# A change to a kernel

A Trainium2 kernel in raw Bass. Each change is traced through the code before it is run; then its result is given, and at the end why.

## The inputs

The reference program's inputs, by name, type and shape:

~~~text
x: float32 [16, 64, 256]
ctx_2048: float32 [16, 64, 256]
g_xattn: float32 [1]
g_ffn: float32 [1]
L0_xattn_gamma: float32 []
L0_ffn_w_gate: float32 [1024, 256]
L0_ffn_w_up: float32 [1024, 256]
L0_ffn_w_down: float32 [256, 1024]
L0_ffn_ln_weight: float32 [1024]
~~~

## The kernel

This version passes the check below. Parts that the changes do not touch are left out, as marked.

~~~python
import concourse.bass as bass
from concourse import mybir
from contextlib import ExitStack
F32 = mybir.dt.float32
BF16 = mybir.dt.bfloat16
ALU = mybir.AluOpType
ACT = mybir.ActivationFunctionType
AX = mybir.AxisListType
P = 128
UNITS, ROWS, COLS = 16, 64, 256
HEADS, DH = 8, 8
INNER = 1024
TILES = UNITS * ROWS // P
KC = COLS // P
IC = INNER // P
BUFS = 4
LN_EPS, CLIP_EPS, RMS_EPS = 1e-5, 1e-5, 1e-6
QMAX = 127.0
ROUND = 1.5 * 2.0 ** 23
SHIFT_ROW = 96
TWO_ONES = 1.0 + 0x3F80 / 2.0 ** 23
LEAD = 5
ITERS = UNITS // BUFS
DMA = 16
FREE = 2
FREE1 = 1
def high_half(ap):
    return ap.bitcast(BF16).rearrange("p (n two) -> p n two", two=2)[:, :, 1]
def build(nc, xh_d, kh_d, vt_d, xtok_d, gx_d, gf_d, gamma_d, wg_d, wu_d, wd_d, lnw_d, scr_q, scr_k, scr_o, scr_i, out_d):
    ctx = ExitStack()
    with ctx:
        def sb(name, shape, dt):
            return ctx.enter_context(nc.sbuf_tensor(name, shape, dt))
        def ps(name, shape, dt):
            return ctx.enter_context(nc.psum_tensor(name, shape, dt))
        def sem(name):
            return ctx.enter_context(nc.semaphore(name))
        FREE_N = HEADS * COLS
        HALF = FREE_N // 2
# ... lines 40 to 48 left out
        vt = sb("vt", [P, KC, UNITS * ROWS], F32)
        vw = sb("vw", [P, 2, KC, HEADS, 32], F32)
        pr = sb("pr", [P, 8, KC, COLS], F32)
        mx = sb("mx", [P, 2, 2 * HEADS], F32)
        mp = sb("mp", [2 * HEADS, 2, P], BF16)
        osb = sb("osb", [P, 2, COLS], F32)
# ... lines 55 to 65 left out
        ones = sb("ones", [P, P], F32)
        gates = sb("gates", [P, 3], F32)
        tg = sb("tg", [P, 2], F32)
        cx = sb("cx", [P, 1], F32)
        x1 = sb("x1", [P, TILES, COLS], F32)
        wf = sb("wf", [P, 3, 2 * INNER], F32)
        wt = sb("wt", [P, 3, 2 * INNER], BF16)
# ... lines 73 to 75 left out
        wsum = sb("wsum", [P, 3], F32)
        wmean = sb("wmean", [P, 3], F32)
        winv = sb("winv", [P, 3], F32)
        lnw = sb("lnw", [P, INNER], F32)
        cd = sb("cd", [P, 1], F32)
# ... lines 81 to 103 left out
        s2 = [ps(f"s2_{n}", [P, 2, 512], F32) for n in range(2)]
        mb = [ps(f"mb_{n}", [P, 512], F32) for n in range(2)]
        mtb = ps("mtb", [P, 512], F32)
        ob = ps("ob", [P, 2, COLS], F32)
        xtp = mb[0][:, 0:128].bitcast(BF16).rearrange("p (c n) -> p c n", c=KC)
        op_ = mb[1][:, 0:COLS]
        htp = mtb[:, :].bitcast(BF16).rearrange("p (c n) -> p c n", c=IC)
        xh_in = [sem(f"xh_in{n}") for n in range(2)]
        kh_in = [sem(f"kh_in{n}") for n in range(2)]
        vt_in = sem("vt_in"); gate_in = sem("gate_in")
        xtok_in = sem("xtok_in"); lnw_in = sem("lnw_in")
        w_in = [sem(f"w_in{n}") for n in range(3)]
        pool_step = sem("pool_step"); q_clear = sem("q_clear"); k_clear = sem("k_clear")
# ... lines 117 to 123 left out
        stack_in = [sem(f"stack_in{n}") for n in range(BUFS)]
        shift_in = [sem(f"shift_in{n}") for n in range(BUFS)]
        max_scored = sem("max_scored"); max_taken = sem("max_taken")
        max_turned = sem("max_turned"); max_cast = sem("max_cast"); max_cut = sem("max_cut")
        scored = sem("scored"); exp_done = sem("exp_done"); v_filled = sem("v_filled")
        pv_done = sem("pv_done"); o_copied = sem("o_copied")
        sums_out = sem("sums_out"); osb_free = sem("osb_free")
        shipped = [sem(f"shipped{n}") for n in range(2)]
        den_inv = sem("den_inv"); den_gated = sem("den_gated")
        inv_out = [sem(f"inv_out{n}") for n in range(2)]; inv_in = [sem(f"inv_in{n}") for n in range(2)]
        att_done = sem("att_done"); finished = sem("finished")
        tanhed = sem("tanhed"); gated = sem("gated")
        w_abs = sem("w_abs"); w_summed = sem("w_summed"); w_stat = sem("w_stat"); w_step = sem("w_step")
        w_ready = sem("w_ready")
# ... lines 138 to 146 left out
        passed = [sem(f"passed{n}") for n in range(4)]
        block = ctx.enter_context(nc.Block())
        STACK0 = [2 * DMA] * BUFS
        SHIFT = 2 * DMA
        STACK = 3 * DMA
        @block.sync
        def _(sp):
            for par in range(2):
                sp.sem_inc(o_out[par], DMA)
            for h in range(2):
                half = slice(h * HALF, (h + 1) * HALF)
                sp.dma_start(qf[:, half], xh_d[:, half]).then_inc(xh_in[h], DMA)
                sp.dma_start(kf[:, half], kh_d[:, half]).then_inc(kh_in[h], DMA)
            for n, g in enumerate((gx_d, gf_d, gamma_d)):
                sp.dma_start(gates[:, n:n + 1], g.rearrange("(a n) -> a n", a=1).to_broadcast((P, 1))).then_inc(gate_in, DMA)
            sp.dma_start(vt[:, :, :], vt_d.rearrange("(c p) n -> p c n", p=P)).then_inc(vt_in, DMA)
            sp.dma_start(wf[:, 0, :].rearrange("p (c n) -> p c n", c=KC), wg_d.rearrange("(c p) n -> p c n", p=P)).then_inc(w_in[0], DMA)
            sp.dma_start(wf[:, 1, :].rearrange("p (c n) -> p c n", c=KC), wu_d.rearrange("(c p) n -> p c n", p=P)).then_inc(w_in[1], DMA)
            sp.dma_start(wf[:, 2, :].rearrange("p (c n) -> p c n", c=IC), wd_d.rearrange("(c p) n -> p c n", p=P)).then_inc(w_in[2], DMA)
            def part_to_dram(scr, at, src, n, h):
                half = slice(h * HALF, (h + 1) * HALF)
                sp.dma_start(scr[:, at, :, half], src[:, n, half]).then_inc(parts_out[h], DMA)
            def parts_to_dram(h):
                for n, done in enumerate((k1_cast, k2_cast, k3_done)):
                    sp.wait_ge(done, h + 1)
                    part_to_dram(scr_k, n, kp, n, h)
                    if n < 2:
                        part_to_dram(scr_k, n + 3, kp, n, h)
                for n, done in enumerate((q1_cast, q2_cast, q3_done)):
                    sp.wait_ge(done, h + 1)
                    part_to_dram(scr_q, n, qp, n, h)
            def load_stack(unit, k, lo, n_cols, arrived):
                src = scr_q[bass.ds(unit, 1), :, :, lo:lo + n_cols].rearrange("o n d c -> (o n d) c")
                sp.dma_start(qs[0:9 * DH, k, lo:lo + n_cols],
                             bass.AP(src.tensor, src.offset, [[0, 3], [FREE_N, 3 * DH], [1, n_cols]])).then_inc(arrived, DMA)
                src = scr_k[bass.ds(unit, 1), :, :, lo:lo + n_cols].rearrange("o n d c -> (o n d) c")
                sp.dma_start(ks[0:9 * DH, k, lo:lo + n_cols],
                             bass.AP(src.tensor, src.offset, [[DH * FREE_N, 3], [FREE_N, 3 * DH], [1, n_cols]])).then_inc(arrived, DMA)
            parts_to_dram(0)
            sp.wait_ge(q_clear, 1)
            sp.wait_ge(k_clear, 1)
            sp.wait_ge(parts_out[0], 8 * DMA)
            load_stack(0, 0, 0, HALF, first_in)
            parts_to_dram(1)
            sp.wait_ge(parts_out[1], 8 * DMA)
            load_stack(0, 0, HALF, HALF, stack_in[0])
            for unit in range(1, BUFS):
                load_stack(unit, unit, 0, FREE_N, stack_in[unit])
            def next_stack(i, k):
                sp.wait_ge(scored, i * 16 + 4 * (k + 1))
                sp.sem_inc(passed[3], 1)
                sp.dma_start(qs[SHIFT_ROW:SHIFT_ROW + 2, k, :], zrow[:, :]).then_inc(stack_in[k], DMA)
                load_stack(i * BUFS + (k + BUFS), k, 0, FREE_N, stack_in[k])
            def shift_rows(i, k):
                buf = k % BUFS
                sp.wait_ge(max_cut, i * BUFS + (k + 1))
                for n in range(2):
                    row = qs[SHIFT_ROW + n:SHIFT_ROW + n + 1, buf, :].rearrange("o (h q) -> o h q", q=P)
                    sp.dma_start(row, mp[:, n, :]).then_inc(shift_in[buf], DMA)
            shift_rows(0, 0)
            shift_rows(0, 1)
            sp.dma_start(x1[:, :, :], xtok_d.rearrange("(t p) n -> p t n", p=P)).then_inc(xtok_in, DMA)
            sp.dma_start(lnw[:, :], lnw_d.rearrange("(a n) -> a n", a=1).to_broadcast((P, INNER))).then_inc(lnw_in, DMA)
            def inv_to_dram(i, m):
                sp.wait_ge(den_gated, i * 2 + (m + 1))
                sp.sem_inc(passed[3], 1)
                sp.dma_start(scr_i[bass.ds(i * 2 + m, 1)].rearrange("o p n -> (o p) n"),
                             inv[:, bass.ds(i * 2 + m, 1), :].rearrange("p o n -> p (o n)")).then_inc(inv_out[m % 2], DMA)
            def inv_by_token(i, m):
                par = m % 2
                sp.wait_ge(att_done, i * 2 + (m - 1 + FREE))
                sp.sem_inc(passed[3], 1)
                sp.wait_ge(inv_out[par], i * DMA + (m // 2 + 1) * DMA)
                sp.sem_inc(passed[3], 1)
                src = scr_i[bass.ds(i * 2 + m, 1)].rearrange("o p n -> (o p) n")
                src = bass.AP(src.tensor, src.offset, [[COLS, 2 * HEADS], [0, DH], [1, COLS]])
                sp.dma_start(invt[:, par, :], src).then_inc(inv_in[par], DMA)
            def turn(i, k, first, last):
                if not last:
                    next_stack(i, k)
                if k == 0 and not first:
                    inv_by_token(i, -2)
                if not last or k + 2 < BUFS:
                    shift_rows(i, k + 2)
                if k == 1 and not first:
                    inv_to_dram(i, -1)
                if k == 2 and not first:
                    inv_by_token(i, -1)
                if k == 3:
                    inv_to_dram(i, 0)
            for k in range(BUFS):
                turn(0, k, True, False)
            with sp.Fori(1, ITERS - 1) as i:
                for k in range(BUFS):
                    turn(i, k, False, False)
            for k in range(BUFS):
                turn(ITERS - 1, k, False, True)
            inv_by_token(ITERS - 1, 0)
            inv_to_dram(ITERS - 1, 1)
            inv_by_token(ITERS - 1, 1)
            out_v = out_d.rearrange("(t p) n -> t p n", p=P)
            with sp.Fori(0, TILES // 2) as i:
                for par in range(2):
                    sp.wait_ge(o_ready, i * 2 + (par + 1 + FREE1))
                    sp.sem_inc(passed[3], 1)
                    sp.dma_start(out_v[bass.ds(i * 2 + par, 1)].rearrange("o p n -> (o p) n"), ot[:, par, :]).then_inc(o_out[par], DMA)
            for par in range(2):
                sp.wait_ge(o_out[par], (TILES // 2 + 1) * DMA)
        @block.gpsimd
        def _(pool):
            pool.sem_inc(att_done, FREE)
            steps = [0]
            def step(ins):
                steps[0] += 1
                ins.then_inc(pool_step, 1)
                pool.wait_ge(pool_step, steps[0])
            step(nc.gpsimd.memset(mhalf[:, :], -0.5))
            nc.gpsimd.memset(ks[64:P, :, :].bitcast(F32), 0.0).then_inc(k_clear, 1)
            pool.wait_ge(k_clear, 1)
            for h in range(2):
                pool.wait_ge(var_eps, h + 1)
                nc.gpsimd.tensor_tensor(rs[:, 4 * h:4 * h + 4], ve[:, 4 * h:4 * h + 4], mhalf[:, 0:4], ALU.pow).then_inc(rstd, 1)
                half = slice(h * HALF, (h + 1) * HALF)
                pool.wait_ge(rk_done, h + 1)
                nc.gpsimd.tensor_tensor(kp[:, 2, half], rk[:, half], high_half(rk[:, half]), ALU.subtract).then_inc(k3_done, 1)
            step(nc.gpsimd.memset(zrow[:, :].bitcast(F32), 0.0))
            nc.gpsimd.memset(ks[SHIFT_ROW:SHIFT_ROW + 2, :, :].bitcast(F32), TWO_ONES).then_inc(consts, 1)
            pool.wait_ge(consts, 1)
            step(nc.gpsimd.memset(ones[:, :], 1.0))
# ... lines 276 to 280 left out
            for buf in range(2):
                for a in range(2):
                    step(nc.gpsimd.memset(vw[:, buf, :, 4 * a:4 * a + 4, 16 * a + 8:16 * a + 16], 1.0))
            pool.wait_ge(vt_in, DMA)
            def fill_values(unit, buf):
                for c in range(KC):
                    for a in range(2):
                        dst = vw[:, buf, c, 4 * a:4 * a + 4, 16 * a:16 * a + 8]
                        src = vt[:, c, bass.ds(unit * ROWS, ROWS)].rearrange("p (g a d) -> p g a d", a=2, d=DH)[:, :, a, :]
                        nc.gpsimd.tensor_copy(dst, src).then_inc(v_filled, 1)
            for unit in range(2):
                fill_values(unit, unit)
            for n in range(3):
                w, wr = wf[:, n, :], wt[:, n, :]
                pool.wait_ge(w_stat, 3)
                nc.gpsimd.tensor_scalar(w, w, winv[:, n:n + 1], ROUND, ALU.mult, ALU.add).then_inc(w_step, 1)
                pool.wait_ge(w_step, 2 * n + 1)
                nc.gpsimd.tensor_scalar(w, w, -ROUND, 1.0, ALU.add, ALU.mult).then_inc(w_step, 1)
                pool.wait_ge(w_step, 2 * n + 2)
                nc.gpsimd.tensor_scalar(wr, w, 1.0, -1.0, ALU.min, ALU.max).then_inc(w_ready, 1)
            def ship(i, k):
                r, tile, unit = k % 2, i * 2 + k // 2, i * BUFS + k
                pool.wait_ge(o_copied, i * BUFS + (k + 1 + 1))
                pool.sem_inc(passed[0], 1)
                pool.dma_start(scr_o[bass.ds(unit, 1)].rearrange("o p n -> (o p) n"), osb[:, r, :]).then_inc(sums_out, DMA)
                pool.wait_ge(sums_out, i * BUFS * DMA + (k + 1) * DMA)
                pool.sem_inc(osb_free, 1)
                base = scr_o[bass.ds(unit, 1)].rearrange("o p n -> (o p) n")
                pool.dma_start(num[ROWS * r:ROWS * (r + 1), bass.ds(tile, 1), :].rearrange("p o n -> p (o n)"),
                               bass.AP(base.tensor, base.offset, [[2 * DH * COLS, HEADS], [COLS, DH], [1, COLS]])).then_inc(shipped[r], DMA)
                base = scr_o[bass.ds(unit, 1), DH:DH + 1].rearrange("o p n -> (o p) n")
                pool.dma_start(den[ROWS * r:ROWS * (r + 1), bass.ds(tile, 1), :].rearrange("p o n -> p (o n)"),
                               bass.AP(base.tensor, base.offset, [[2 * DH * COLS, HEADS], [COLS // DH, DH], [1, COLS // DH]])).then_inc(shipped[r], DMA)
            def refill(i, k):
                pool.wait_ge(pv_done, i * 8 + (2 * (k + 2) + FREE))
                fill_values(i * BUFS + (k + 3), (k + 3) % 2)
            def add_attention(i, m):
                tile, par = i * 2 + m, m % 2
                att = num[:, bass.ds(tile, 1), :].rearrange("p o n -> p (o n)")
                xin = x1[:, bass.ds(tile, 1), :].rearrange("p o n -> p (o n)")
                pool.wait_ge(inv_in[par], i * DMA + (m // 2 + 1) * DMA)
                pool.sem_inc(passed[0], 1)
                nc.gpsimd.tensor_tensor(att, att, invt[:, par, :], ALU.mult).then_inc(att_done, 1)
                pool.wait_ge(att_done, i * 2 + (m + 1 + FREE))
                pool.sem_inc(passed[0], 1)
                nc.gpsimd.tensor_tensor(xin, xin, att, ALU.add).then_inc(finished, 1)
            def turn(i, k, first, last):
                ship(i, k)
                if not last or k + 3 < BUFS:
                    refill(i, k)
                if k % 2 == 0 and not first:
                    add_attention(i, k // 2 - 2)
            pool.wait_ge(xtok_in, DMA)
            pool.wait_ge(pv_done, 2 + FREE)
            fill_values(2, 0)
            for k in range(BUFS):
                turn(0, k, True, False)
            with pool.Fori(1, ITERS - 1) as i:
                for k in range(BUFS):
                    turn(i, k, False, False)
            for k in range(BUFS):
                turn(ITERS - 1, k, False, True)
            def rstd_x(n, t0, count):
                pool.wait_ge(a_var, n + 1)
                nc.gpsimd.tensor_tensor(rs2[:, t0:t0 + count], ve2[:, t0:t0 + count], mhalf[:, 0:count], ALU.pow).then_inc(a_rstd, 1)
            def rstd_h(t, par):
                pool.wait_ge(b_var, t + 1)
                nc.gpsimd.tensor_tensor(rh[:, par:par + 1], vh[:, par:par + 1], mhalf[:, 0:1], ALU.pow).then_inc(b_rstd, 1)
            def weigh(t, par, first):
                pool.wait_ge(z_done, t * 2 + 2)
                if not first:
                    pool.wait_ge(y_max, t - 1)
                nc.gpsimd.tensor_tensor(y[:, par, :], z[:, par, :, :].rearrange("p a n -> p (a n)"), lnw[:, :], ALU.mult).then_inc(y_done, 1)
            def scale_y(t, par, first):
                pool.wait_ge(y_scale, t + 1)
                if not first:
                    pool.wait_ge(y_int, t)
                pool.sem_inc(passed[0], 1)
                nc.gpsimd.tensor_scalar(yr, y[:, par, :], sh[:, par:par + 1], ROUND, ALU.mult, ALU.add).then_inc(y_scaled, 1)
                pool.wait_ge(y_scaled, t + 1)
            def period(t, m, lo, hi):
                par = m % 2
                if m - 1 >= lo and m - 1 < hi:
                    rstd_h(t + (m - 1), 1 - par)
                if m < hi:
                    weigh(t + m, par, lo == 0 and m < 2)
                if m - 1 >= lo and m - 1 < hi:
                    scale_y(t + (m - 1), 1 - par, lo == 0 and m - 1 < 1)
# ... lines 369 to 378 left out
                    period(i * 2, m, -9, 99)
            period(0, TILES, 0, TILES)
        @block.scalar
        def _(act):
            act.sem_inc(exp_done, FREE)
            act.sem_inc(osb_free, FREE)
            act.sem_inc(o_copied, 1)
            def cast(dst, n, src, h, ready, at, done):
                half = slice(h * HALF, (h + 1) * HALF)
                act.wait_ge(ready, at)
                nc.scalar.activation(dst[:, n, half], high_half(src[:, half]), ACT.Copy).then_inc(done, 1)
            cast(kp, 0, kf, 0, kh_in[0], DMA, k1_cast)
            cast(kp, 0, kf, 1, kh_in[1], DMA, k1_cast)
            for h in range(2):
                cast(kp, 1, rk, h, rk_done, h + 1, k2_cast)
                cast(qp, 0, qf, h, normed, 4 * (h + 1), q1_cast)
                cast(qp, 1, rq, h, rq_done, h + 1, q2_cast)
            act.wait_ge(gate_in, 3 * DMA)
            nc.scalar.activation(tg[:, :], gates[:, 0:2], ACT.Tanh).then_inc(tanhed, 1)
            def exps(i, b):
                act.wait_ge(pv_done, i * 8 + (b + 1))
                for pair in range(2):
                    act.wait_ge(scored, i * 16 + (2 * b + pair + 1))
                    slot = 4 * (b % 2) + 2 * pair
                    nc.scalar.activation(pr[:, slot:slot + 2, :, :].rearrange("p h c n -> p h (c n)"), s2[pair][:, :, :],
                                         ACT.Exp, scale=float(DH) ** -0.5).then_inc(exp_done, 1)
            def copy_sums(i, k):
                r = k % 2
                act.wait_ge(osb_free, i * BUFS + (k + 1))
                act.wait_ge(pv_done, i * 8 + (2 * k + 2 + FREE))
                nc.scalar.activation(osb[:, r, :], ob[:, r, :], ACT.Copy).then_inc(o_copied, 1)
            def cast_maxima(i, k):
                first = isinstance(i, int) and i == 0 and k == 0
                act.wait_ge(max_turned, i * BUFS + (k + 1))
                if not first:
                    act.wait_ge(shift_in[(k - 1) % BUFS], i * SHIFT + ((k - 1) // BUFS + 1) * SHIFT)
                nc.scalar.activation(mp[:, 0, :], mtb[0:2 * HEADS, 0:P], ACT.Copy).then_inc(max_cast, 1)
            cast_maxima(0, 0)
            cast_maxima(0, 1)
# ... lines 418 to 435 left out
            def copy_xt(t, first):
                act.wait_ge(x_turned, t + 1)
                if not first:
                    act.wait_ge(gu_done, t * 2)
                nc.scalar.activation(xt[:, :, :], xtp, ACT.Copy).then_inc(x_copied, 1)
            def silu(t, first):
                for h in range(2):
                    act.wait_ge(gu_done, t * 2 + (h + 1))
                    if not first:
                        act.wait_ge(z_done, t * 2 + (h - 1))
                    act.sem_inc(passed[1], 1)
                    nc.scalar.activation(sg[:, h, :], s2[h][:, 0, :], ACT.Silu,
                                         scale=gsc[:, bass.ds(t, 1)]).then_inc(silued, 1)
            def square(t, par, first):
                act.wait_ge(z_done, t * 2 + 2)
                if not first:
                    act.wait_ge(squared, t)
                    act.wait_ge(b_var, t - 1)
                nc.scalar.activation(sq[:, :], z[:, par, :, :].rearrange("p a n -> p (a n)"), ACT.Square,
                                     accum_out=ss[:, par:par + 1]).then_inc(squared, 1)
            def to_int(t):
                act.wait_ge(y_scaled, t + 1)
                act.wait_ge(h_turned, t + FREE1)
                nc.scalar.activation(yi[:, :], yr, ACT.Copy, bias=-ROUND).then_inc(y_int, 1)
            def period(t, m, lo, hi):
                par = m % 2
                if m - 2 >= lo and m - 2 < hi:
                    to_int(t + (m - 2))
                if m < hi:
                    square(t + m, par, lo == 0 and m < 2)
                if m + 2 < hi:
                    copy_xt(t + (m + 2), False)
                if m + 1 < hi:
                    silu(t + (m + 1), False)
# ... lines 470 to 482 left out
        def _(dve):
# ... lines 484 to 486 left out
            for h in range(2):
# ... lines 488 to 500 left out
                for j in heads:
                    cols = qf[:, j * COLS:(j + 1) * COLS]
                    nc.vector.tensor_scalar(cols, cols, mv[:, j, 0:1], rs[:, j:j + 1], ALU.subtract, ALU.mult).then_inc(normed, 1)
                dve.wait_ge(normed, 4 * h + 4)
                nc.vector.tensor_tensor(rq[:, half], qf[:, half], high_half(qf[:, half]), ALU.subtract).then_inc(rq_done, 1)
                dve.wait_ge(rq_done, h + 1)
                nc.vector.tensor_tensor(qp[:, 2, half], rq[:, half], high_half(rq[:, half]), ALU.subtract).then_inc(q3_done, 1)
            dve.wait_ge(tanhed, 1)
            nc.vector.tensor_scalar(cx[:, :], tg[:, 0:1], gates[:, 2:3], None, ALU.mult).then_inc(gated, 1)
            def maxima(i, b, cut=None):
                unit, a = b // 2, b % 2
                if a == 0 and not (isinstance(i, int) and i == 0 and b < 4):
                    dve.wait_ge(max_turned, i * 4 + (unit - 1))
                for h in range(4):
                    dve.wait_ge(max_scored, i * 32 + (4 * b + h + 1))
                    j = 4 * a + h
                    nc.vector.tensor_reduce(mx[:, unit % 2, 2 * j:2 * j + 2], mb[h % 2][:, :].rearrange("p (c n) -> p c n", c=KC),
                                            axis=AX.X, op=ALU.max, negate=True).then_inc(max_taken, 1)
                    if cut is not None and h == 1:
                        cut_maxima(i, cut)
            def cut_maxima(i, k):
                dve.wait_ge(max_cast, i * BUFS + (k + 1))
                nc.vector.tensor_tensor(mp[:, 1, :], mtb[0:2 * HEADS, 0:P], mp[:, 0, :], ALU.subtract).then_inc(max_cut, 1)
            def invert(i, m):
                tile = i * 2 + m
                for r in range(2):
                    dve.wait_ge(shipped[r], i * 4 * DMA + (m + 1) * 2 * DMA)
                d = den[:, bass.ds(tile, 1), :].rearrange("p o n -> p (o n)")
                v = inv[:, bass.ds(tile, 1), :].rearrange("p o n -> p (o n)")
                nc.vector.reciprocal(d, d).then_inc(den_inv, 1)
                dve.wait_ge(den_inv, i * 2 + (m + 1))
                nc.vector.tensor_scalar(v, d, cx[:, 0:1], None, ALU.mult).then_inc(den_gated, 1)
            for b in range(8):
                maxima(0, b, b // 2 - 1 if b in (2, 4, 6) else None)
                if b == LEAD - 1:
                    dve.wait_ge(w_summed, 1)
                    nc.vector.tensor_scalar(wmean[:, :], mtb[:, P:P + 3], 1.0 / (COLS * INNER), CLIP_EPS,
                                            ALU.mult, ALU.max).then_inc(w_stat, 1)
                    dve.wait_ge(w_stat, 1)
                    nc.vector.reciprocal(winv[:, :], wmean[:, :]).then_inc(w_stat, 1)
                    nc.vector.tensor_scalar(cd[:, :], wmean[:, 2:3], tg[:, 1:2], 1.0 / QMAX, ALU.mult, ALU.mult).then_inc(w_stat, 1)
            dve.wait_ge(gated, 1)
            def turn(i, first):
                for b in range(8):
                    maxima(i + 1, b, b // 2 - 1 if b % 2 == 0 else None)
                    if b == 0 and not first:
                        invert(i, -1)
                    if b == 4:
                        invert(i, 0)
            turn(0, True)
            with dve.Fori(1, ITERS - 1) as i:
                turn(i, False)
            cut_maxima(ITERS - 1, BUFS - 1)
            invert(ITERS - 1, -1)
            def quantise_x(n, t0, count):
                tiles, cols = range(t0, t0 + count), slice(t0, t0 + count)
                for t in tiles:
                    dve.wait_ge(finished, t + 1)
                    nc.vector.bn_stats(st2[:, t, :], x1[:, t, :]).then_inc(a_stat, 1)
                for t in tiles:
                    dve.wait_ge(a_stat, t + 1)
                    nc.vector.bn_aggr(mv2[:, t, :], st2[:, t, :]).then_inc(a_mean, 1)
                dve.wait_ge(a_mean, t0 + count)
                nc.vector.tensor_scalar(ve2[:, cols], mv2[:, cols, 1], LN_EPS, None, ALU.add).then_inc(a_var, 1)
                dve.wait_ge(a_rstd, n + 1)
                for t in tiles:
                    nc.vector.tensor_scalar(xn[:, t, :], x1[:, t, :], mv2[:, t, 0:1], rs2[:, t:t + 1],
                                            ALU.subtract, ALU.mult).then_inc(a_normed, 1)
                for t in tiles:
                    dve.wait_ge(a_normed, t + 1)
                    nc.vector.tensor_reduce(am[:, t:t + 1], xn[:, t, :], axis=AX.X, op=ALU.max,
                                            apply_absolute_value=True).then_inc(a_max, 1)
                dve.wait_ge(a_max, t0 + count)
                nc.vector.tensor_scalar(ams[:, cols], am[:, cols], CLIP_EPS, 1.0 / QMAX, ALU.max, ALU.mult).then_inc(a_scale, 1)
                dve.wait_ge(a_scale, 2 * n + 1)
                nc.vector.reciprocal(asc[:, cols], ams[:, cols]).then_inc(a_scale, 1)
                nc.vector.tensor_scalar(usc[:, cols], ams[:, cols], wmean[:, 1:2], None, ALU.mult).then_inc(scales, 1)
                nc.vector.tensor_scalar(gsc[:, cols], ams[:, cols], wmean[:, 0:1], None, ALU.mult).then_inc(scales, 1)
                dve.wait_ge(scales, 3 * n + 1)
                nc.vector.scalar_tensor_tensor(out=us2[:, cols], in0=usc[:, cols], scalar=1.0 / INNER, in1=usc[:, cols],
                                               op0=ALU.mult, op1=ALU.mult).then_inc(scales, 1)
                dve.wait_ge(a_scale, 2 * n + 2)
                for t in tiles:
                    last = nc.vector.tensor_scalar(xn[:, t, :], xn[:, t, :], asc[:, t:t + 1], ROUND, ALU.mult, ALU.add)
                    last.then_inc(a_round, 1)
                for t in tiles:
                    dve.wait_ge(a_round, t + 1)
                    nc.vector.tensor_scalar(xi[:, t, :], xn[:, t, :], -ROUND, None, ALU.add).then_inc(x_int, 1)
            def gate_up(t, par, first):
                for h in range(2):
                    dve.wait_ge(silued, t * 2 + (h + 1))
                    if not first and h == 0:
                        dve.wait_ge(squared, t - 1)
                        dve.wait_ge(y_done, t - 1)
                    nc.vector.tensor_tensor(z[:, par, h, :], s2[h][:, 1, :], sg[:, h, :], ALU.mult).then_inc(z_done, 1)
            def mean_square(t, par):
                dve.wait_ge(squared, t + 1)
                nc.vector.tensor_scalar(vh[:, par:par + 1], ss[:, par:par + 1], us2[:, bass.ds(t, 1)], RMS_EPS,
                                        ALU.mult, ALU.add).then_inc(b_var, 1)
# ... lines 600 to 614 left out
            def copy_ht(t):
                dve.wait_ge(h_turned, t + (1 + FREE1))
                dve.wait_ge(down_done, t + FREE1)
                nc.vector.tensor_copy(ht[:, :, :], htp).then_inc(h_copied, 1)
            def result(t, par, stored):
                dve.wait_ge(down_done, t + (1 + FREE1))
                dve.wait_ge(o_out[par], stored)
                xin = x1[:, bass.ds(t, 1), :].rearrange("p o n -> p (o n)")
                nc.vector.scalar_tensor_tensor(out=ot[:, par, :], in0=op_, scalar=osc[:, par:par + 1], in1=xin,
                                               op0=ALU.mult, op1=ALU.add).then_inc(o_ready, 1)
            def period(t, m, lo, hi, stored):
                par = m % 2
                if m - 1 >= lo and m - 1 < hi:
                    mean_square(t + (m - 1), 1 - par)
                if m < hi:
                    gate_up(t + m, par, lo == 0 and m < 2)
                if m - 2 >= lo and m - 2 < hi:
                    copy_ht(t + (m - 2))
                if m - 2 >= lo and m - 2 < hi:
                    result(t + (m - 2), par, stored)
                if m - 1 >= lo and m - 1 < hi:
                    scale_h(t + (m - 1), 1 - par)
# ... lines 637 to 649 left out
        def _(pe):
# ... lines 651 to 653 left out
            def buf_of(b):
                return b // 2 % BUFS
            def columns(stack, b, j, c):
                return stack[:, buf_of(b), j * COLS + c * P:j * COLS + (c + 1) * P]
            def head(stack, b, j):
                return stack[:, buf_of(b), j * COLS:(j + 1) * COLS]
            def score_for_max(i, b, h):
                start = isinstance(i, int) and i == 0 and b == 0
                j = 4 * (b % 2) + h
                if start and h == 0:
                    pe.wait_ge(first_in, 2 * DMA)
                elif h == 0 and (b % 2 == 0 or isinstance(i, int) and i == 0 and b == 1):
                    pe.wait_ge(stack_in[buf_of(b)], i * STACK + (b // 8 * STACK + STACK0[buf_of(b)]))
                if not (start and h < 2):
                    pe.wait_ge(max_taken, i * 32 + (4 * b + h - 1))
                for c in range(KC):
                    mm = nc.tensor.matmul(mb[h % 2][:, c * COLS:(c + 1) * COLS], columns(qs, b, j, c), head(ks, b, j),
                                          start=True, stop=True)
                mm.then_inc(max_scored, 1)
            def score(i, b, h):
                j = 4 * (b % 2) + h
                pair = h // 2
                if h == 0 and b % 2 == 0:
                    pe.wait_ge(shift_in[buf_of(b)], i * SHIFT + (b // 8 + 1) * SHIFT)
                if h % 2 == 0:
                    pe.wait_ge(exp_done, i * 16 + (2 * b + pair + 1))
                for c in range(KC):
                    mm = nc.tensor.matmul(s2[pair][:, h % 2, c * COLS:(c + 1) * COLS], columns(ks, b, j, c), head(qs, b, j),
                                          start=True, stop=True)
                if h % 2:
                    mm.then_inc(scored, 1)
            def values(i, b):
                unit, a = b // 2, b % 2
                r = unit % 2
                pe.wait_ge(exp_done, i * 16 + (2 * b + 2 + FREE))
                if a == 0:
                    pe.wait_ge(v_filled, i * 16 + 4 * (unit + 1))
                    pe.wait_ge(o_copied, i * 4 + (unit + 1))
                for c in range(KC):
                    for g in range(4):
                        mm = nc.tensor.matmul(ob[32 * g:32 * g + 32, r, :], vw[:, r, c, 4 * a + g, :],
                                              pr[:, 4 * (b % 2) + g, c, :],
                                              start=(a == 0 and c == 0), stop=(a == 1 and c == KC - 1))
                mm.then_inc(pv_done, 1)
            def turn_maxima(i, k):
                if not (isinstance(i, int) and i == 0 and k == 0):
                    pe.wait_ge(max_cut, i * 4 + k)
                pe.wait_ge(max_taken, i * 32 + 8 * (k + 1))
                nc.tensor.transpose(mtb[0:2 * HEADS, 0:P], mx[:, k % 2, :], ident[:, :]).then_inc(max_turned, 1)
            def batch(i, b, more_max, more_scores, turn):
                for h in range(4):
                    if more_max:
                        score_for_max(i, b + LEAD, h)
                    if more_scores:
                        score(i, b + 1, h)
                values(i, b)
                if turn:
                    turn_maxima(i, b // 2 + 2)
            pe.wait_ge(consts, 3)
            pe.wait_ge(q_clear, 1)
            pe.wait_ge(k_clear, 1)
            for b in range(LEAD):
                for h in range(4):
                    score_for_max(0, b, h)
                if b % 2:
                    turn_maxima(0, b // 2)
            pe.wait_ge(max_cut, 2)
            pe.wait_ge(w_abs, 3)
            nc.tensor.matmul(mtb[:, P:P + 3], ones[:, :], wsum[:, :], start=True, stop=True).then_inc(w_summed, 1)
            for h in range(4):
                score(0, 0, h)
            with pe.Fori(0, ITERS - 1) as i:
                for b in range(8):
                    batch(i, b, True, True, b % 2 == 0)
            for b in range(8):
                batch(ITERS - 1, b, b + LEAD < 8, b < 7, b % 2 == 0 and b // 2 + 2 < BUFS)
            def turn_x(t, first):
                pe.wait_ge(x_int, t + 1)
                if not first:
                    pe.wait_ge(x_copied, t)
                for c in range(KC):
                    mm = nc.tensor.transpose(xtp[:, c, :], xi[:, t, c * P:(c + 1) * P] if isinstance(t, int)
                                             else xi[:, bass.ds(t, 1), c * P:(c + 1) * P].rearrange("p o n -> p (o n)"), identb[:, :])
                mm.then_inc(x_turned, 1)
            def gate_up(t, first):
                pe.wait_ge(x_copied, t + 1)
                for h in range(2):
                    if not first:
                        pe.wait_ge(z_done, t * 2 + (h - 1))
                    for n, w in enumerate((wgt, wut)):
                        for c in range(KC):
                            mm = nc.tensor.matmul(s2[h][:, n, :], xt[:, c, :], w[:, c, h * 512:(h + 1) * 512],
                                                  start=(c == 0), stop=(c == KC - 1))
                    mm.then_inc(gu_done, 1)
            def turn_h(t):
                pe.wait_ge(y_int, t + 1)
                pe.wait_ge(h_copied, t + FREE1)
                for c in range(IC):
                    mm = nc.tensor.transpose(htp[:, c, :], yi[:, c * P:(c + 1) * P], identb[:, :])
                mm.then_inc(h_turned, 1)
            def down(t):
                pe.wait_ge(h_copied, t + (1 + FREE1))
                pe.wait_ge(o_ready, t + FREE1)
                for c in range(IC):
                    mm = nc.tensor.matmul(op_, ht[:, c, :], wdt[:, c, :], start=(c == 0), stop=(c == IC - 1))
                mm.then_inc(down_done, 1)
            def period(t, m, lo, hi):
                if m - 2 >= lo and m - 2 < hi:
                    turn_h(t + (m - 2))
                if m + 2 < hi:
                    turn_x(t + (m + 2), False)
                if m + 1 < hi:
                    gate_up(t + (m + 1), False)
                if m - 2 >= lo and m - 2 < hi:
                    down(t + (m - 2))
# ... lines 769 to 779 left out
def kernel(**inputs):
# ... lines 781 to 784 left out
    def by_head_row(t):
        return t.reshape(UNITS, HEADS // 2, 2, DH, COLS).transpose(0, 3, 2, 1, 4).reshape(P, HEADS * COLS)
# ... lines 787 to 801 left out
    args = [nc.dram_tensor(k, v.shape, mybir.dt.from_np(v.dtype), kind="ExternalInput").ap() for k, v in arrays.items()]
    scratch = [nc.dram_tensor("scr_q", (UNITS, 3, DH, HEADS * COLS), BF16, kind="Internal").ap(),
               nc.dram_tensor("scr_k", (UNITS, 5, DH, HEADS * COLS), BF16, kind="Internal").ap(),
               nc.dram_tensor("scr_o", (UNITS, P, COLS), F32, kind="Internal").ap(),
               nc.dram_tensor("scr_i", (TILES, P, COLS // DH), F32, kind="Internal").ap()]
    out = nc.dram_tensor("out_x", (UNITS * ROWS, COLS), F32, kind="ExternalOutput").ap()
# ... lines 808 to 811 left out
~~~

## The check

Each version is built for the chip and then run in the instruction-level simulator with its race detector on. The run must end, and the outputs must be finite and agree with the reference within bounds. A version can fail by a data race, a semaphore race, a deadlock, NaN or inf, wrong values, a read of memory that it has not written, or a refusal by the build. The simulator fills memory that was never written with NaN and refuses most reads of bytes that still belong to an earlier tile.

## Change 1, to the kernel above

~~~diff
--- before.py
+++ after.py
@@ -107,6 +107,7 @@
         ob = ps("ob", [P, 2, COLS], F32)
         xtp = mb[0][:, 0:128].bitcast(BF16).rearrange("p (c n) -> p c n", c=KC)
         op_ = mb[1][:, 0:COLS]
+        wsp = mb[1][:, COLS:COLS + 3]
         htp = mtb[:, :].bitcast(BF16).rearrange("p (c n) -> p c n", c=IC)
         xh_in = [sem(f"xh_in{n}") for n in range(2)]
         kh_in = [sem(f"kh_in{n}") for n in range(2)]
@@ -127,7 +128,7 @@
         max_turned = sem("max_turned"); max_cast = sem("max_cast"); max_cut = sem("max_cut")
         scored = sem("scored"); exp_done = sem("exp_done"); v_filled = sem("v_filled")
         pv_done = sem("pv_done"); o_copied = sem("o_copied")
-        sums_out = sem("sums_out"); osb_free = sem("osb_free")
+        sums_out = [sem(f"sums_out{n}") for n in range(2)]; osb_free = sem("osb_free")
         shipped = [sem(f"shipped{n}") for n in range(2)]
         den_inv = sem("den_inv"); den_gated = sem("den_gated")
         inv_out = [sem(f"inv_out{n}") for n in range(2)]; inv_in = [sem(f"inv_in{n}") for n in range(2)]
@@ -159,10 +160,6 @@
                 sp.dma_start(kf[:, half], kh_d[:, half]).then_inc(kh_in[h], DMA)
             for n, g in enumerate((gx_d, gf_d, gamma_d)):
                 sp.dma_start(gates[:, n:n + 1], g.rearrange("(a n) -> a n", a=1).to_broadcast((P, 1))).then_inc(gate_in, DMA)
-            sp.dma_start(vt[:, :, :], vt_d.rearrange("(c p) n -> p c n", p=P)).then_inc(vt_in, DMA)
-            sp.dma_start(wf[:, 0, :].rearrange("p (c n) -> p c n", c=KC), wg_d.rearrange("(c p) n -> p c n", p=P)).then_inc(w_in[0], DMA)
-            sp.dma_start(wf[:, 1, :].rearrange("p (c n) -> p c n", c=KC), wu_d.rearrange("(c p) n -> p c n", p=P)).then_inc(w_in[1], DMA)
-            sp.dma_start(wf[:, 2, :].rearrange("p (c n) -> p c n", c=IC), wd_d.rearrange("(c p) n -> p c n", p=P)).then_inc(w_in[2], DMA)
             def part_to_dram(scr, at, src, n, h):
                 half = slice(h * HALF, (h + 1) * HALF)
                 sp.dma_start(scr[:, at, :, half], src[:, n, half]).then_inc(parts_out[h], DMA)
@@ -187,6 +184,7 @@
             sp.wait_ge(k_clear, 1)
             sp.wait_ge(parts_out[0], 8 * DMA)
             load_stack(0, 0, 0, HALF, first_in)
+            sp.dma_start(vt[:, :, :], vt_d.rearrange("(c p) n -> p c n", p=P)).then_inc(vt_in, DMA)
             parts_to_dram(1)
             sp.wait_ge(parts_out[1], 8 * DMA)
             load_stack(0, 0, HALF, HALF, stack_in[0])
@@ -205,6 +203,9 @@
                     sp.dma_start(row, mp[:, n, :]).then_inc(shift_in[buf], DMA)
             shift_rows(0, 0)
             shift_rows(0, 1)
+            sp.dma_start(wf[:, 0, :].rearrange("p (c n) -> p c n", c=KC), wg_d.rearrange("(c p) n -> p c n", p=P)).then_inc(w_in[0], DMA)
+            sp.dma_start(wf[:, 1, :].rearrange("p (c n) -> p c n", c=KC), wu_d.rearrange("(c p) n -> p c n", p=P)).then_inc(w_in[1], DMA)
+            sp.dma_start(wf[:, 2, :].rearrange("p (c n) -> p c n", c=IC), wd_d.rearrange("(c p) n -> p c n", p=P)).then_inc(w_in[2], DMA)
             sp.dma_start(x1[:, :, :], xtok_d.rearrange("(t p) n -> p t n", p=P)).then_inc(xtok_in, DMA)
             sp.dma_start(lnw[:, :], lnw_d.rearrange("(a n) -> a n", a=1).to_broadcast((P, INNER))).then_inc(lnw_in, DMA)
             def inv_to_dram(i, m):
@@ -224,16 +225,16 @@
             def turn(i, k, first, last):
                 if not last:
                     next_stack(i, k)
-                if k == 0 and not first:
-                    inv_by_token(i, -2)
+                if k == 3 and not first:
+                    inv_to_dram(i, -1)
                 if not last or k + 2 < BUFS:
                     shift_rows(i, k + 2)
+                if k == 0 and not first:
+                    inv_to_dram(i, -2)
                 if k == 1 and not first:
-                    inv_to_dram(i, -1)
-                if k == 2 and not first:
+                    inv_by_token(i, -2)
+                if k == 3 and not first:
                     inv_by_token(i, -1)
-                if k == 3:
-                    inv_to_dram(i, 0)
             for k in range(BUFS):
                 turn(0, k, True, False)
             with sp.Fori(1, ITERS - 1) as i:
@@ -241,9 +242,9 @@
                     turn(i, k, False, False)
             for k in range(BUFS):
                 turn(ITERS - 1, k, False, True)
-            inv_by_token(ITERS - 1, 0)
-            inv_to_dram(ITERS - 1, 1)
-            inv_by_token(ITERS - 1, 1)
+            for m in range(2):
+                inv_to_dram(ITERS - 1, m)
+                inv_by_token(ITERS - 1, m)
             out_v = out_d.rearrange("(t p) n -> t p n", p=P)
             with sp.Fori(0, TILES // 2) as i:
                 for par in range(2):
@@ -290,20 +291,13 @@
                         nc.gpsimd.tensor_copy(dst, src).then_inc(v_filled, 1)
             for unit in range(2):
                 fill_values(unit, unit)
-            for n in range(3):
-                w, wr = wf[:, n, :], wt[:, n, :]
-                pool.wait_ge(w_stat, 3)
-                nc.gpsimd.tensor_scalar(w, w, winv[:, n:n + 1], ROUND, ALU.mult, ALU.add).then_inc(w_step, 1)
-                pool.wait_ge(w_step, 2 * n + 1)
-                nc.gpsimd.tensor_scalar(w, w, -ROUND, 1.0, ALU.add, ALU.mult).then_inc(w_step, 1)
-                pool.wait_ge(w_step, 2 * n + 2)
-                nc.gpsimd.tensor_scalar(wr, w, 1.0, -1.0, ALU.min, ALU.max).then_inc(w_ready, 1)
-            def ship(i, k):
+            def send(i, k):
+                pool.wait_ge(o_copied, i * BUFS + (k + 1 + FREE1))
+                pool.sem_inc(passed[0], 1)
+                pool.dma_start(scr_o[bass.ds(i * BUFS + k, 1)].rearrange("o p n -> (o p) n"), osb[:, k % 2, :]).then_inc(sums_out[k % 2], DMA)
+            def fetch(i, k):
                 r, tile, unit = k % 2, i * 2 + k // 2, i * BUFS + k
-                pool.wait_ge(o_copied, i * BUFS + (k + 1 + 1))
-                pool.sem_inc(passed[0], 1)
-                pool.dma_start(scr_o[bass.ds(unit, 1)].rearrange("o p n -> (o p) n"), osb[:, r, :]).then_inc(sums_out, DMA)
-                pool.wait_ge(sums_out, i * BUFS * DMA + (k + 1) * DMA)
+                pool.wait_ge(sums_out[r], i * 2 * DMA + (k // 2 + 1) * DMA)
                 pool.sem_inc(osb_free, 1)
                 base = scr_o[bass.ds(unit, 1)].rearrange("o p n -> (o p) n")
                 pool.dma_start(num[ROWS * r:ROWS * (r + 1), bass.ds(tile, 1), :].rearrange("p o n -> p (o n)"),
@@ -312,8 +306,8 @@
                 pool.dma_start(den[ROWS * r:ROWS * (r + 1), bass.ds(tile, 1), :].rearrange("p o n -> p (o n)"),
                                bass.AP(base.tensor, base.offset, [[2 * DH * COLS, HEADS], [COLS // DH, DH], [1, COLS // DH]])).then_inc(shipped[r], DMA)
             def refill(i, k):
-                pool.wait_ge(pv_done, i * 8 + (2 * (k + 2) + FREE))
-                fill_values(i * BUFS + (k + 3), (k + 3) % 2)
+                pool.wait_ge(pv_done, i * 8 + (2 * (k + 1) + FREE))
+                fill_values(i * BUFS + (k + 2), k % 2)
             def add_attention(i, m):
                 tile, par = i * 2 + m, m % 2
                 att = num[:, bass.ds(tile, 1), :].rearrange("p o n -> p (o n)")
@@ -325,14 +319,14 @@
                 pool.sem_inc(passed[0], 1)
                 nc.gpsimd.tensor_tensor(xin, xin, att, ALU.add).then_inc(finished, 1)
             def turn(i, k, first, last):
-                ship(i, k)
-                if not last or k + 3 < BUFS:
+                if not last or k + 2 < BUFS:
                     refill(i, k)
-                if k % 2 == 0 and not first:
-                    add_attention(i, k // 2 - 2)
+                send(i, k)
+                if not (first and k == 0):
+                    fetch(i, k - 1)
+                if k >= 2 and not first:
+                    add_attention(i, k - 4)
             pool.wait_ge(xtok_in, DMA)
-            pool.wait_ge(pv_done, 2 + FREE)
-            fill_values(2, 0)
             for k in range(BUFS):
                 turn(0, k, True, False)
             with pool.Fori(1, ITERS - 1) as i:
@@ -340,6 +334,7 @@
                     turn(i, k, False, False)
             for k in range(BUFS):
                 turn(ITERS - 1, k, False, True)
+            fetch(ITERS - 1, BUFS - 1)
             def rstd_x(n, t0, count):
                 pool.wait_ge(a_var, n + 1)
                 nc.gpsimd.tensor_tensor(rs2[:, t0:t0 + count], ve2[:, t0:t0 + count], mhalf[:, 0:count], ALU.pow).then_inc(a_rstd, 1)
@@ -382,7 +377,7 @@
         def _(act):
             act.sem_inc(exp_done, FREE)
             act.sem_inc(osb_free, FREE)
-            act.sem_inc(o_copied, 1)
+            act.sem_inc(o_copied, FREE1)
             def cast(dst, n, src, h, ready, at, done):
                 half = slice(h * HALF, (h + 1) * HALF)
                 act.wait_ge(ready, at)
@@ -532,26 +527,35 @@
                 nc.vector.tensor_scalar(v, d, cx[:, 0:1], None, ALU.mult).then_inc(den_gated, 1)
             for b in range(8):
                 maxima(0, b, b // 2 - 1 if b in (2, 4, 6) else None)
-                if b == LEAD - 1:
-                    dve.wait_ge(w_summed, 1)
-                    nc.vector.tensor_scalar(wmean[:, :], mtb[:, P:P + 3], 1.0 / (COLS * INNER), CLIP_EPS,
-                                            ALU.mult, ALU.max).then_inc(w_stat, 1)
-                    dve.wait_ge(w_stat, 1)
-                    nc.vector.reciprocal(winv[:, :], wmean[:, :]).then_inc(w_stat, 1)
-                    nc.vector.tensor_scalar(cd[:, :], wmean[:, 2:3], tg[:, 1:2], 1.0 / QMAX, ALU.mult, ALU.mult).then_inc(w_stat, 1)
             dve.wait_ge(gated, 1)
             def turn(i, first):
                 for b in range(8):
                     maxima(i + 1, b, b // 2 - 1 if b % 2 == 0 else None)
-                    if b == 0 and not first:
+                    if b == 2 and not first:
                         invert(i, -1)
-                    if b == 4:
+                    if b == 6:
                         invert(i, 0)
             turn(0, True)
             with dve.Fori(1, ITERS - 1) as i:
                 turn(i, False)
             cut_maxima(ITERS - 1, BUFS - 1)
+            dve.wait_ge(w_summed, 1)
+            nc.vector.tensor_scalar(wmean[:, :], wsp, 1.0 / (COLS * INNER), CLIP_EPS, ALU.mult, ALU.max).then_inc(w_stat, 1)
+            dve.wait_ge(w_stat, 1)
+            nc.vector.reciprocal(winv[:, :], wmean[:, :]).then_inc(w_stat, 1)
+            nc.vector.tensor_scalar(cd[:, :], wmean[:, 2:3], tg[:, 1:2], 1.0 / QMAX, ALU.mult, ALU.mult).then_inc(w_stat, 1)
+            dve.wait_ge(w_stat, 3)
+            def ternary(n):
+                w = wf[:, n, :]
+                nc.vector.tensor_scalar(w, w, winv[:, n:n + 1], ROUND, ALU.mult, ALU.add).then_inc(w_step, 1)
+                dve.wait_ge(w_step, 2 * n + 1)
+                nc.vector.tensor_scalar(w, w, -ROUND, 1.0, ALU.add, ALU.min).then_inc(w_step, 1)
+                dve.wait_ge(w_step, 2 * n + 2)
+                nc.vector.tensor_scalar(wt[:, n, :], w, -1.0, None, ALU.max).then_inc(w_ready, 1)
+            ternary(0)
+            ternary(1)
             invert(ITERS - 1, -1)
+            ternary(2)
             def quantise_x(n, t0, count):
                 tiles, cols = range(t0, t0 + count), slice(t0, t0 + count)
                 for t in tiles:
@@ -682,19 +686,20 @@
                                           start=True, stop=True)
                 if h % 2:
                     mm.then_inc(scored, 1)
-            def values(i, b):
+            def values(i, b, c):
                 unit, a = b // 2, b % 2
                 r = unit % 2
-                pe.wait_ge(exp_done, i * 16 + (2 * b + 2 + FREE))
-                if a == 0:
+                if c == 0:
+                    pe.wait_ge(exp_done, i * 16 + (2 * b + 2 + FREE))
+                if a == 0 and c == 0:
                     pe.wait_ge(v_filled, i * 16 + 4 * (unit + 1))
                     pe.wait_ge(o_copied, i * 4 + (unit + 1))
-                for c in range(KC):
-                    for g in range(4):
-                        mm = nc.tensor.matmul(ob[32 * g:32 * g + 32, r, :], vw[:, r, c, 4 * a + g, :],
-                                              pr[:, 4 * (b % 2) + g, c, :],
-                                              start=(a == 0 and c == 0), stop=(a == 1 and c == KC - 1))
-                mm.then_inc(pv_done, 1)
+                for g in range(4):
+                    mm = nc.tensor.matmul(ob[32 * g:32 * g + 32, r, :], vw[:, r, c, 4 * a + g, :],
+                                          pr[:, 4 * (b % 2) + g, c, :],
+                                          start=(a == 0 and c == 0), stop=(a == 1 and c == KC - 1))
+                if c == KC - 1:
+                    mm.then_inc(pv_done, 1)
             def turn_maxima(i, k):
                 if not (isinstance(i, int) and i == 0 and k == 0):
                     pe.wait_ge(max_cut, i * 4 + k)
@@ -706,7 +711,8 @@
                         score_for_max(i, b + LEAD, h)
                     if more_scores:
                         score(i, b + 1, h)
-                values(i, b)
+                    if h % 2:
+                        values(i, b, h // 2)
                 if turn:
                     turn_maxima(i, b // 2 + 2)
             pe.wait_ge(consts, 3)
@@ -717,9 +723,6 @@
                     score_for_max(0, b, h)
                 if b % 2:
                     turn_maxima(0, b // 2)
-            pe.wait_ge(max_cut, 2)
-            pe.wait_ge(w_abs, 3)
-            nc.tensor.matmul(mtb[:, P:P + 3], ones[:, :], wsum[:, :], start=True, stop=True).then_inc(w_summed, 1)
             for h in range(4):
                 score(0, 0, h)
             with pe.Fori(0, ITERS - 1) as i:
@@ -727,6 +730,9 @@
                     batch(i, b, True, True, b % 2 == 0)
             for b in range(8):
                 batch(ITERS - 1, b, b + LEAD < 8, b < 7, b % 2 == 0 and b // 2 + 2 < BUFS)
+                if b == 2:
+                    pe.wait_ge(w_abs, 3)
+                    nc.tensor.matmul(wsp, ones[:, :], wsum[:, :], start=True, stop=True).then_inc(w_summed, 1)
             def turn_x(t, first):
                 pe.wait_ge(x_int, t + 1)
                 if not first:
~~~

### Trace

1. Hunks in order.
 - `wsp`: a view of `mb[1]`, columns 256 to 258.
 - `sums_out`: split by parity.
 - SP: the `vt` load moves behind the first `load_stack`, and the three `wf` loads move behind `shift_rows(0, 1)`.
 - SP `turn` and its tail: new places for `inv_to_dram` and `inv_by_token`.
 - Pool: the weight rounding is removed; `ship` becomes `send` and `fetch`; `refill` and `add_attention` are re-placed; a last `fetch` is added.
 - ACT: `FREE1` replaces the literal 1.
 - DVE: weight statistics move behind the loop, `ternary` is new, `invert` goes to b == 2 and b == 6.
 - PE: `values` is split by `c`, and the weight-sum matmul moves to the last iteration after b == 2.

2. Can `wsp` overwrite scores not yet reduced? Its columns lie in the half written by `score_for_max(..., h=3)`, c = 1. The last such score is batch 7 of i = 3, issued inside `batch(3, 2)`. That batch ends with `turn_maxima(3, 3)`, since 1 + 2 < 4, and it waits `max_taken` for 96 + 32 = 128, the total of reductions. The matmul follows on PE, so no DVE read of that bank remains. DVE reads `wsp` after `w_summed`. The next writer of `mb[1]` is `down`, behind `h_copied`, which DVE raises later in its stream. The output is three fp32 columns inside one bank.

3. PE lost `wait_ge(max_cut, 2)`. Does `mtb` lose a guard? Its next writer is `turn_maxima(0, 2)` in the loop, which waits `max_cut` for 0 * 4 + 2. The old reader of `mtb[:, P:P + 3]` is gone as well.

4. Late weight loads. SP reaches them after `max_cut` 2, which needs `cast_maxima(0, 1)` on ACT and the cut at DVE batch 4. The printed casts precede lines 418 to 435, where the weight sums apparently lie (left out). PE and DVE no longer wait for `w_summed` in the prologue, so SP's path there does not depend on the weights. The `vt` load precedes `parts_to_dram(1)`; Pool issues both `k3_done` increments before `vt_in`, so that closes too.

5. `ternary` on DVE: ACT's reads of `wf` are ordered by `w_abs` 3, PE, `w_summed`. `w_step` waits are 2n + 1 and 2n + 2, giving 1, 2, 3, 4, 5, 6, each directly behind its increment. `winv` is covered by `w_stat` 3. Values: round, add -ROUND with min 1, then max -1 into bf16; this equals the old clamp. The operands are SBUF tensors with a [P, 1] scalar and immediates, legal on VectorE. `w_ready` still reaches 3.

6. `fill_values`: units 0 and 1 come first, then `refill(i, k)` fills unit 4i + k + 2 into buffer k % 2 after `pv_done` 8i + 2(k + 1) + 2, that is after unit 4i + k. For i = 0, units 2 to 5; i = 3, only k = 0 and 1, units 14 and 15. The order matches `v_filled` 4(unit + 1).

7. `send` and `fetch`. At i = 1, k = 0, `fetch(1, -1)` has r = 1, tile 1, unit 3, and waits `sums_out[1]` for 32 + 0: the sends of units 1 and 3. For k = 1 it takes unit 4 with 32 + 16 = 48 on parity 0: units 0, 2, 4. The last call takes unit 15 with 96 + 32 = 128, eight sends. Only one send per parity is in flight, because `fetch(k)` comes before `send(k + 2)`. `osb_free` for copy u needs fetch u - 2, the same buffer.

8. Can later fetches meet an `invert` wait on `shipped[r]` early? Fetch k + 2 waits for send k + 2, issued after fetch k. The Trainium skill's DMA page says all 16 engines post on a software-generated DMA and that each increment lands only after every earlier write of that engine across its queues. The full `sums_out` count therefore proves that fetch k has landed before fetch k + 2 is issued.

9. SP and DVE ordering, middle trip i = 1. SP k = 0: `shift_rows(1, 2)` needs cut 6, made in DVE batch 14; `inv_to_dram` of tile 0 needs `invert(0, 0)`, right behind batch 14, which needs units 0 and 1 fetched (Pool turn 2 of trip 0). k = 1 issues `inv_by_token` of tile 0, with `inv_out[0]` at 16. k = 3: `inv_to_dram(1, -1)` needs `invert(1, -1)`, behind batch 18, while the following `shift_rows(1, 5)` needs the cut in batch 20. That agrees with DVE's order. Tile 1 needs `fetch(1, -1)`, after values batch 9, and PE reaches that with DVE only at batch 14 or so. No circle.

10. Pool against SP. `add_attention(i, -2)` at k = 2 needs SP's k = 1 work; `add_attention(i, -1)` at k = 3 needs the cut of unit 4i + 5, reached with PE at batch 8i + 7. Fills through unit 4i + 5 and fetches through 4i + 2 are already issued by Pool then, so PE and ACT are not held. `invt` reuse: `att_done` 2i - 1 or 2i leaves tiles through 2i - 4 or 2i - 3 consumed, the same parity.

11. Last trip. `cut_maxima(3, 3)` precedes the `w_summed` wait, so shift rows of unit 15 are not delayed. Tile 5 is inverted after two `ternary` calls; Pool waits for it in turn 3, while unit 15 can finish because fetches 12 and 13 are out. SP's tail then takes tiles 6 and 7 with `den_gated` 7 and 8. The DVE and Pool callers for these two tiles are left out.

12. Split `values`. The accumulation order in each quadrant of `ob` is unchanged; only matmuls to other banks intervene. `c == 0` now waits `exp_done` 2b + 4 ahead of heads 2 and 3, where `score` at h = 2 waits for that same number. It also waits `o_copied` for unit u - 1 before pair 1 of batch b + 1 is scored. Would ACT have to finish `exps(b + 1)` first? Only if `copy_sums(u - 1)` stands behind it; that order is in the left-out lines. The printed waits allow the copy as soon as batch 2u-1 is done and, from u = 3 on, fetch u - 3 has raised `osb_free`, and nothing printed forces the later place.

13. Weighing: every printed count and bank closes. The riskiest new access is the `wsp` write into the bank of the last scores, closed by `max_taken` 128 in `turn_maxima(3, 3)`. The residual doubt is ACT's unseen order in step 12, which could only give a hang. The forecast is a pass.

Verdict before the run: it passes the check (chance of passing: 84 in 100).

### Result

The version passed the check.

## Why change 1 passed

A near version failed with a semaphore race:

~~~text
SemaphoreRace: Pool (I-419) waits for semaphore $150 sums_out >= 16, which can be met by Pool (I-409) (incremented it to 16) and also by Pool (I-417) (incremented it to 32): on hardware the wait may pass after either.
~~~

From that version to this one:

~~~diff
--- before.py
+++ after.py
@@ -129,5 +129,5 @@
         scored = sem("scored"); exp_done = sem("exp_done"); v_filled = sem("v_filled")
         pv_done = sem("pv_done"); o_copied = sem("o_copied")
-        sums_out = sem("sums_out"); osb_free = sem("osb_free")
+        sums_out = [sem(f"sums_out{n}") for n in range(2)]; osb_free = sem("osb_free")
         shipped = [sem(f"shipped{n}") for n in range(2)]
         den_inv = sem("den_inv"); den_gated = sem("den_gated")
@@ -295,8 +295,8 @@
                 pool.wait_ge(o_copied, i * BUFS + (k + 1 + FREE1))
                 pool.sem_inc(passed[0], 1)
-                pool.dma_start(scr_o[bass.ds(i * BUFS + k, 1)].rearrange("o p n -> (o p) n"), osb[:, k % 2, :]).then_inc(sums_out, DMA)
+                pool.dma_start(scr_o[bass.ds(i * BUFS + k, 1)].rearrange("o p n -> (o p) n"), osb[:, k % 2, :]).then_inc(sums_out[k % 2], DMA)
             def fetch(i, k):
                 r, tile, unit = k % 2, i * 2 + k // 2, i * BUFS + k
-                pool.wait_ge(sums_out, i * BUFS * DMA + (k + 1) * DMA)
+                pool.wait_ge(sums_out[r], i * 2 * DMA + (k // 2 + 1) * DMA)
                 pool.sem_inc(osb_free, 1)
                 base = scr_o[bass.ds(unit, 1)].rearrange("o p n -> (o p) n")
~~~

The riskiest place is `fetch`, which now runs one turn behind `send`. In the first trip Pool issues `send(0, 0)`, then `send(0, 1)`, and only then waits in `fetch(0, 0)`, so two stores into `scr_o` are in flight.

The near version counted both on one `sums_out`. Its message names the wait `sums_out >= 16` and two increments, to 16 and to 32; likely these are `fetch(0, 0)` and the sends of units 0 and 1. The DMA page states the rule: with two DMAs in flight on one semaphore, early engine completions of the second can fill the count for the first. The fetch could then read sums of unit 0 that have not landed.

`sums_out[k % 2]` closes it. On one parity, `fetch(k)` waits before `send(k + 2)` is issued, so each wait has a single outstanding increment behind it. The counts agree: unit 0 waits for 16, unit 3 on parity 1 for 32 + 0 = 32, unit 4 for 32 + 16 = 48, unit 15 for 96 + 32 = 128.

The kernel before the change kept one semaphore safely because `ship` waited on `sums_out` directly after its own store.

The trace in hindsight. The forecast was right. Step 4 has one wrong detail: the prologue wait removed from PE was on `w_abs`, and only DVE's was on `w_summed`. Step 7 decided it: it ran the parity counts to 128 and showed one send per parity in flight, each parity with its own semaphore, and that split of `sums_out` is what the near version lacked. It did not mention the race that a shared semaphore would give.

Steps 4, 11 and 12 rested partly on left-out lines, as they said: the weight sums, the callers for the last two tiles, and the ACT order around `copy_sums`. Step 5's claim that ACT's reads of `wf` end before `w_abs` 3 rests on left-out lines too, without saying so. The pass settles step 12's doubt about a hang in the simulator; a chip run was not run.

To carry over. When a DMA's completion wait is moved behind the issue of the next DMA, check whether both increment the same semaphore; each transfer in flight that is waited for separately needs its own, with the wait counts recomputed for the split, unless the later increment is ordered after the increments that the earlier wait counts.
